# A change to a kernel

A Trainium2 kernel in raw Bass. Each change is traced through the code before it is run; then its result is given, and at the end why.

## The inputs

From the reference program:

~~~python
kernel_name = 'mk_adaln_d1_jaxref_r8_1d7159'
~~~

The reference program's inputs, by name, type and shape:

~~~text
L0_attn_x: float32 [16, 256, 128]
L0_attn_Wq: float32 [128, 128]
L0_attn_Wk: float32 [128, 128]
L0_attn_Wv: float32 [128, 128]
L0_attn_Wo: float32 [128, 128]
L0_ffn_Wqkv: float32 [6, 128, 3072]
L0_ffn_q_scale: float32 [6, 64]
L0_ffn_k_scale: float32 [6, 64]
L0_ffn_Wo: float32 [6, 1024, 128]
L0_ffn_ln_g: float32 [6, 128]
L0_ffn_ln_b: float32 [6, 128]
L0_ffn_W1: float32 [6, 128, 682]
L0_ffn_b1: float32 [6, 682]
L0_ffn_W2: float32 [6, 341, 128]
L0_ffn_b2: float32 [6, 128]
L0_c: float32 [16, 128]
L0_wmod: float32 [128, 768]
~~~

## The kernel

This version passes the check below. Parts that the changes do not touch are left out, as marked.

~~~python
from contextlib import ExitStack
import numpy as np
import concourse.bass as bass
from concourse import mybir
F32 = mybir.dt.float32
BF16 = mybir.dt.bfloat16
ACT = mybir.ActivationFunctionType
ALU = mybir.AluOpType
AX = mybir.AxisListType
P = 128
D = 128
B, S = 16, 256
TPB = S // P
NT = B * TPB
DEPTH = 6
H, DH = 16, 64
INNER = H * DH
PAIRS = H // 2
WIN = 32
WIDE = WIN + P
F = 341
FCH = [(0, 128), (128, 128), (256, 85)]
HPC = 8
CH = HPC * DH
KQ = 4
AT = NT + 1
YT = NT + 2
ST = NT * PAIRS + 2
OT = 2 * NT + 1
FT = 4
NF = NT // FT
MASKED = -1.0e25
EPS = 1e-5
RMS_SCALE = float(D) ** -0.5
POOL_SETUP = 9
QK_SCALE = 8.0
ATT1_SCALE = float(D) ** -0.5
CR = 2
CHUNK_COL = [0, INNER, CH, INNER + CH, 2 * INNER, 2 * INNER + CH]
def build(nc, a_x, a_wq, a_wk, a_wv, a_wo, f_wqkv, f_qs, f_ks, f_wo, f_g, f_b, f_w1, f_b1, f_w2, f_b2,
          c_in, wmod, ident_in, masks_in, center_in, rope_in, out):
    with ExitStack() as ctx:
        def sb(name, shape, dt=F32):
            return ctx.enter_context(nc.sbuf_tensor(name, shape, dt))
        def sem(name):
            return ctx.enter_context(nc.semaphore(name))
        bank = [ctx.enter_context(nc.psum_tensor(f"bank{i}", [P, 512], F32)) for i in range(8)]
        ident = sb("ident", [P, P])
        identb = sb("identb", [P, P], BF16)
        mask_f = sb("mask_f", [P, P + WIDE + P])
# ... lines 51 to 102 left out
        w2 = sb("w2", [P, 3, D])
        lng = sb("lng", [P, 1])
        lnb = sb("lnb", [P, 1])
        lnb_l = sb("lnb_l", [P, P])
        b1r = sb("b1r", [P, 2 * F])
        b2r = sb("b2r", [P, D])
        bias1 = sb("bias1", [P, 2 * F])
        xs = sb("xs", [P, D])
        yT = sb("yT", [P, 2, P + 1])
        sq = sb("sq", [P, 2, CH])
        rc = sb("rc", [P, 2, CH])
        rs = sb("rs", [P, 2, CH])
        rsum = sb("rsum", [P, 2, CH])
        rot = sb("rot", [P, CH])
        n2 = sb("n2", [P, KQ, HPC])
        n2g = sb("n2g", [P, KQ, HPC])
        rn = sb("rn", [P, 2, KQ, HPC])
        qT = sb("qT", [P, 2, 2, PAIRS, P])
        kTe = sb("kTe", [P, PAIRS, P])
        kTo = sb("kTo", [P, PAIRS, WIDE])
        v = sb("v", [P, 2, INNER])
        vt = sb("vt", [WIN, INNER])
        nmax = sb("nmax", [P, 2, 2])
        shift = sb("shift", [P, 2, 2])
        psm = sb("psm", [P, 2, 2])
        pinv = sb("pinv", [P, 2, 2])
# ... lines 129 to 137 left out
        rsf = sb("rsf", [P, 2, FT])
        ha = sb("ha", [P, 2, F])
        hg = sb("hg", [P, 2, F])
        gg = sb("gg", [P, 2, F])
        hm = sb("hm", [P, 2, F])
        hT = sb("hT", [P, 2, 3 * P])
# ... lines 144 to 146 left out
        x_full = sem("x_full")
# ... lines 148 to 150 left out
        rsum_done, guard_done, rn_done, rot_done = (sem(n) for n in ("rsum_done", "guard_done", "rn_done", "rot_done"))
        rot_turned, t_copied, v_done = (sem(n) for n in ("rot_turned", "t_copied", "v_done"))
# ... lines 153 to 159 left out
        f_xs, f_xT, f_yT, f_yc, f_ss, f_var, f_rstd = (
            sem(n) for n in ("f_xs", "f_xT", "f_yT", "f_yc", "f_ss", "f_var", "f_rstd"))
        f_h, f_hb, f_gelu, f_hm, f_hT, f_hTc, f_z = (
            sem(n) for n in ("f_h", "f_hb", "f_gelu", "f_hm", "f_hT", "f_hTc", "f_z"))
        scaled, gated = sem("scaled"), sem("gated")
        G = [bank[0], bank[1]]
        T = bank[2]
        SIM = [bank[3], bank[4]]
        PT = bank[5]
        O = bank[6]
        Z = bank[7]
        FH = [(bank[5], bank[6]), (bank[0], bank[1])]
        FT_B, FYC, FHT, FZ = bank[2], bank[3], bank[4], bank[7]
        N_CONST, N_ATTN, N_FFN = 12, 4, 7
        DA, AA, PA, GA = 26, 12, 7, 4
        def settle(eng):
            eng.wait_ge(pool_setup, POOL_SETUP)
        block = ctx.enter_context(nc.Block())
        @block.sync
        def _(sp):
            x_dram = a_x.rearrange("b (t p) d -> p (b t) d", p=P)
            o_dram = out.rearrange("b (t p) d -> p (b t) d", p=P)
            for dst, src in ((crow[:], c_in), (ident[:], ident_in), (wmod_s[:], wmod), (mask_f[:], masks_in),
                             (w1q[:], a_wq), (w1k[:], a_wk), (w1v[:], a_wv), (w1o[:], a_wo),
                             (center[:], center_in), (rope[:], rope_in)):
                sp.dma_start(dst, src).then_inc(const_in, 16)
            for i in range(2):
                half = slice(i * NT // 2, (i + 1) * NT // 2)
                sp.dma_start(x1[:, half, :], x_dram[:, half, :]).then_inc(const_in, 16)
            with sp.Fori(0, DEPTH) as L:
# ... lines 190 to 193 left out
                sp.dma_start(wo[:], f_wo[bass.ds(L, 1)].rearrange("l (c p) n -> p (l c) n", p=P)).then_inc(attn_w_in, 16)
                sp.dma_start(scales[:, 0, :], f_ks[bass.ds(L, 1)].to_broadcast([P, DH])).then_inc(attn_w_in, 16)
                sp.dma_start(scales[:, 1, :], f_qs[bass.ds(L, 1)].to_broadcast([P, DH])).then_inc(attn_w_in, 16)
                sp.wait_ge(x_full, (L + 1) * B)
                sp.dma_start(w1[:], f_w1[bass.ds(L, 1)].rearrange("l p n -> p (l n)")).then_inc(ffn_w_in, 16)
                sp.dma_start(w2[:, 0:2, :], f_w2[bass.ds(L, 1), 0:2 * P].rearrange("l (c p) n -> p (l c) n", p=P)).then_inc(ffn_w_in, 16)
                sp.dma_start(w2[0:F - 2 * P, 2, :], f_w2[bass.ds(L, 1), 2 * P:F].rearrange("l p n -> p (l n)")).then_inc(ffn_w_in, 16)
                sp.dma_start(lng[:], f_g[bass.ds(L, 1)].rearrange("l p -> p l")).then_inc(ffn_w_in, 16)
                sp.dma_start(lnb[:], f_b[bass.ds(L, 1)].rearrange("l p -> p l")).then_inc(ffn_w_in, 16)
# ... lines 203 to 214 left out
        def _(pool):
            for s in (xs_ready, rsum_done, guard_done, rn_done, rot_done, f_var, f_rstd, f_hm):
                pool.sem_inc(s, CR)
            nc.gpsimd.memset(neg_half[:], -0.5).then_inc(pool_setup, 1)
            nc.gpsimd.memset(eps[:], EPS).then_inc(pool_setup, 1)
            nc.gpsimd.memset(x[:, 0, :], 0.0).then_inc(pool_setup, 1)
            nc.gpsimd.memset(x[:, NT + 1:, :], 0.0).then_inc(pool_setup, 1)
            nc.gpsimd.memset(oT[:], 0.0).then_inc(pool_setup, 1)
            nc.gpsimd.memset(yTf[:, :, :, 0:1], 0.0).then_inc(pool_setup, 1)
            nc.gpsimd.memset(yT[:, :, 0:1], 0.0).then_inc(pool_setup, 1)
            pool.wait_ge(pool_setup, POOL_SETUP - 2)
            nc.gpsimd.memset(qT[0:DH, :, 1], 0.0).then_inc(pool_setup, 1)
            pool.wait_ge(pool_setup, POOL_SETUP - 1)
            nc.gpsimd.memset(qT[DH:P, :, 0], 0.0).then_inc(pool_setup, 1)
            pool.wait_ge(pool_setup, POOL_SETUP)
            with pool.Fori(0, B) as b:
                for half in range(2):
                    pool.wait_ge(m_act, b * AA + (3, AA)[half])
                    nc.gpsimd.tensor_tensor(var1[:], ssq[:], eps[:, 0:TPB], ALU.add).then_inc(m_pool, 1)
                    pool.wait_ge(m_pool, b * GA + (2 * half + 1))
                    nc.gpsimd.tensor_tensor(rstd[:], var1[:], neg_half[:, 0:TPB], ALU.pow).then_inc(m_pool, 1)
            def load_x(tile):
                nc.gpsimd.tensor_copy(xs[:], x[:, tile, :].rearrange("p a d -> p (a d)")).then_inc(xs_ready, 1)
            def rotary_sum(a, c):
                n = a * KQ + c
                pool.wait_ge(prod_done, n + (1 + CR))
                if c % 2 == 0:
                    pool.wait_ge(rot_turned, n + (CR - 1))
                nc.gpsimd.tensor_tensor(rsum[:, c % 2, :], rc[:, c % 2, :], rs[:, c % 2, :], ALU.add).then_inc(rsum_done, 1)
            def norm_factor(a, c, par):
                settle(pool)
                pool.wait_ge(red_done, a * KQ + (c + 1 + CR))
                done = a * KQ + (c + (0 if c % 2 else 2) + CR)
                nc.gpsimd.tensor_scalar(n2g[:, c, :], n2[:, c, :], 1e-24, None, ALU.max).then_inc(guard_done, 1)
                pool.wait_ge(guard_done, done)
                nc.gpsimd.tensor_tensor(rn[:, par, c, :], n2g[:, c, :], neg_half[:], ALU.pow).then_inc(rn_done, 1)
            def rotate(a, following, par):
                for c in (0, 2):
                    rotary_sum(a, c)
                    if c == 0:
                        load_x(following)
                    rotary_sum(a, c + 1)
                    norm_factor(a, c + 1, par)
                    pool.wait_ge(rn_done, a * KQ + (c + 1 + CR))
                    pool.wait_ge(rot_turned, a * KQ + (c + CR))
                    nc.gpsimd.tensor_tensor(
                        rot[:].rearrange("p (h d) -> p h d", d=DH),
                        rsum[:, 1, :].rearrange("p (h d) -> p h d", d=DH),
                        rn[:, par, c + 1, :, None].to_broadcast([P, HPC, DH]), ALU.mult).then_inc(rot_done, 1)
                    norm_factor(a, c, par)
            with pool.Fori(0, DEPTH) as L:
                pool.wait_ge(attn_w_in, (L + 1) * (16 * N_ATTN))
                pool.wait_ge(x_full, (L + 1) * B)
                for i in range(4):
                    s = scales[:, i // 2, :].rearrange("p (x d) -> p x d", x=2)
                    if i % 2:
                        s = s[:, ::-1, :]
                    for t in range(TPB):
                        nc.gpsimd.tensor_tensor(
                            tables[:, i, t, :].rearrange("p (x d) -> p x d", x=2),
                            rope[:, i, t, :].rearrange("p (x d) -> p x d", x=2), s, ALU.mult).then_inc(tables_done, 1)
                load_x(bass.ds(1, 1))
                rotate(L * AT, bass.ds(2, 1), 0)
# ... lines 278 to 280 left out
                def rstd_ffn(k, slot):
                    pool.wait_ge(f_ss, k * FT + (FT + CR))
                    nc.gpsimd.tensor_tensor(vaf[:], ssf[:], eps[:, 0:FT], ALU.add).then_inc(f_var, 1)
                    pool.wait_ge(f_var, k + (1 + CR))
                    nc.gpsimd.tensor_tensor(rsf[:, slot, :], vaf[:], neg_half[:, 0:FT], ALU.pow).then_inc(f_rstd, 1)
                rstd_ffn(L * (NF + 1), 0)
                with pool.Fori(0, NF // 2) as f:
                    for slot in range(2):
                        k = L * (NF + 1) + f * 2 + slot
                        m = (L * NF + f * 2 + slot) * FT
                        for i in range(FT):
                            pool.wait_ge(f_gelu, m + (i + 1 + CR))
                            pool.wait_ge(f_hT, m + (i - 1 + CR))
                            nc.gpsimd.tensor_tensor(hm[:, i % 2, :], ha[:, i % 2, :], gg[:, i % 2, :], ALU.mult).then_inc(f_hm, 1)
                            if i == 1:
                                rstd_ffn(k + 1, 1 - slot)
        @block.scalar
        def _(act):
# ... lines 299 to 327 left out
            def exps(e, g, s, par):
                N = WIDE if par else P
                act.wait_ge(shift_done, e + (s + 1 + CR))
                act.wait_ge(pt_done, g + (s - 1 + CR))
                slot = s % 2
                for h in range(2):
                    c, col = (0 if s < 4 else 2), (2 * s + h) % HPC
                    last = nc.scalar.activation(pr[:, slot, h, 0:N], SIM[slot][:, h * N:(h + 1) * N], ACT.Exp,
                                                scale=rn[:, par, c, col:col + 1], bias=shift[:, slot, h:h + 1],
                                                accum_out=psm[:, slot, h:h + 1])
                last.then_inc(exp_done, 1)
            def pt_copy(g, s, par):
                act.wait_ge(pt_done, g + (s + 1 + CR))
                act.wait_ge(pv_done, g + (s - 1 + CR))
                n = 2 * P + (2 * WIN if par else 0)
                nc.scalar.activation(pT[:, s % 2, 0:n], PT[:, 0:n], ACT.Copy).then_inc(pt_copied, 1)
            def o_copy(pairs, u, w, half):
                act.wait_ge(pv_done, pairs + CR)
                act.wait_ge(wo_done, w + ((0 if half else 1) + CR))
                nc.scalar.activation(oT[:, 4 * half:4 * half + 4, :], O[:].rearrange("p (c t) -> p c t", c=4),
                                     ACT.Copy).then_inc(o_copied, 1)
            def y_copy(y, par):
                if par:
                    act.wait_ge(xT_done, y + (1 + CR))
                    act.wait_ge(yT_ready, y + CR)
                    nc.scalar.activation(yT[64:P, 1, 0:1], yT[64:P, 0, P:P + 1], ACT.Copy)
                else:
                    act.wait_ge(xT_done, y + (1 + CR))
                nc.scalar.activation(yT[0:64, par, 0:P], T[0:64, 0:P], ACT.Copy)
                nc.scalar.activation(yT[64:P, par, 1:P + 1], T[64:P, 0:P], ACT.Copy).then_inc(yT_ready, 1)
            def square(a, c):
                act.wait_ge(chunk_done, a * 6 + (c + 1 + CR))
                act.wait_ge(red_done, a * KQ + (c - 1 + CR))
                nc.scalar.activation(sq[:, c % 2, :], G[c % 2][:], ACT.Square).then_inc(sq_done, 1)
            def t_copy(a, c, par):
# ... lines 363 to 371 left out
                else:
                    dst = kTe[:, half, :]
                nc.scalar.activation(dst, src, ACT.Copy).then_inc(t_copied, 1)
            def v_copy(a, c, par):
                act.wait_ge(chunk_done, a * 6 + (KQ + c + 1 + CR))
                nc.scalar.activation(v[:, par, c * CH:(c + 1) * CH], G[c % 2][:], ACT.Copy).then_inc(v_done, 1)
            def tile(e, b, a, y, w, u, par, batch):
                g = b * PAIRS
# ... lines 380 to 413 left out
            with act.Fori(0, DEPTH) as L:
# ... lines 415 to 434 left out
                def front(k, slot):
                    act.wait_ge(f_xT, k + (1 + CR))
                    turned = FT_B[:].rearrange("p (b t) -> p b t", b=FT // TPB)
                    nc.scalar.activation(yTf[0:64, slot, :, 0:S], turned[0:64], ACT.Copy)
                    nc.scalar.activation(yTf[64:P, slot, :, 1:S + 1], turned[64:P], ACT.Copy).then_inc(f_yT, 1)
                def squares(k):
                    act.wait_ge(f_yc, k + (1 + CR))
                    for i in range(FT):
                        nc.scalar.activation(sqf[:, i, :], FYC[:, i * P:(i + 1) * P], ACT.Square, scale=RMS_SCALE,
                                             accum_out=ssf[:, i:i + 1]).then_inc(f_ss, 1)
                front(L * (NF + 1), 0)
                squares(L * (NF + 1))
                with act.Fori(0, NF // 2) as f:
                    for slot in range(2):
                        k = L * (NF + 1) + f * 2 + slot
                        m = (L * NF + f * 2 + slot) * FT
                        for i in range(FT + 1):
                            if i < FT:
                                act.wait_ge(f_hb, m + (i + 1 + CR))
                                act.wait_ge(f_hm, m + (i - 1 + CR))
                                nc.scalar.activation(gg[:, i % 2, :], hg[:, i % 2, :], ACT.Gelu).then_inc(f_gelu, 1)
                            if i >= 1:
                                act.wait_ge(f_hT, m + (i + CR))
                                nc.scalar.activation(hT[:, (i - 1) % 2, :], FHT[:, 0:3 * P], ACT.Copy).then_inc(f_hTc, 1)
                            if i == 0:
                                front(k + 1, 1 - slot)
                            if i == 1:
                                squares(k + 1)
        @block.vector
        def _(dve):
            for s in (red_done, prod_done, max_done, shift_done, inv_done, norm_done, x_upd, w1g_done, bias_done, f_xs, f_hb):
# ... lines 466 to 468 left out
            dve.wait_ge(const_in, 16 * N_CONST)
            nc.vector.tensor_copy(identb[:], ident[:]).then_inc(dve_setup, 1)
            nc.vector.tensor_copy(masks[:], mask_f[:]).then_inc(dve_setup, 1)
            dve.wait_ge(pe_setup, 1)
            nc.vector.tensor_copy(cT[:], bank[0][:, 0:B]).then_inc(dve_setup, 1)
            dve.wait_ge(act_setup, 1)
            nc.vector.tensor_scalar(cden[:], csig[:], 1.0, None, ALU.add).then_inc(dve_setup, 1)
            dve.wait_ge(dve_setup, 12)
            nc.vector.reciprocal(cinv[:], cden[:]).then_inc(dve_setup, 1)
            dve.wait_ge(dve_setup, 13)
            nc.vector.tensor_tensor(csilu[:], cT[:], cinv[:], ALU.mult).then_inc(dve_setup, 1)
            dve.wait_ge(dve_setup, 14)
            with dve.Fori(0, B) as b:
                tiles = bass.ds(b * TPB, TPB)
                stream = bass.ds(b * TPB + 1, TPB)
                at = b * DA
                def centred(first, src):
                    nc.vector.tensor_reduce(tsum[:], src, AX.X, ALU.add).then_inc(m_dve, 1)
                    dve.wait_ge(m_dve, at + first)
                    nc.vector.tensor_scalar(nmean[:], tsum[:], -1.0 / D, None, ALU.mult).then_inc(m_dve, 1)
                    dve.wait_ge(m_dve, at + (first + 1))
                    nc.vector.tensor_tensor(xc[:], src, nmean[:, :, None].to_broadcast([P, TPB, D]),
                                            ALU.add).then_inc(m_dve, 1)
                nc.vector.tensor_copy(cb_l[:], csilu[:, bass.ds(b, 1)].to_broadcast([P, P])).then_inc(m_dve, 1)
                centred(2, x1[:, tiles, :])
                dve.wait_ge(m_act, b * AA + 1)
                nc.vector.tensor_scalar(mod[:, 1::3, :], mod[:, 1::3, :], 1.0, None, ALU.add)
                nc.vector.tensor_scalar(gate_pos[:], mod[:, 2::3, :], 0.25, None, ALU.max).then_inc(m_dve, 1)
                nc.vector.tensor_scalar(gate_sign[:], mod[:, 2::3, :], 0.0, 2.0, ALU.is_ge, ALU.mult).then_inc(m_dve, 1)
                dve.wait_ge(m_dve, at + 5)
                nc.vector.scalar_tensor_tensor(out=gate_abs[:], in0=mod[:, 2::3, :], scalar=-1.0, in1=gate_pos[:],
                                               op0=ALU.mult, op1=ALU.max).then_inc(m_dve, 1)
                dve.wait_ge(m_dve, at + 7)
                nc.vector.scalar_tensor_tensor(out=ga[:], in0=gate_sign[:, 0, :], scalar=-1.0, in1=gate_abs[:, 0, :],
                                               op0=ALU.add, op1=ALU.mult).then_inc(m_dve, 1)
                nc.vector.scalar_tensor_tensor(out=gb[:, bass.ds(b, 1), :].rearrange("p a d -> p (a d)"), in0=gate_sign[:, 1, :],
                                               scalar=-1.0, in1=gate_abs[:, 1, :], op0=ALU.add, op1=ALU.mult).then_inc(m_dve, 1)
                dve.wait_ge(m_pool, b * GA + 2)
                for t in range(TPB):
                    nc.vector.scalar_tensor_tensor(out=h1[:, t, :], in0=xc[:, t, :], scalar=rstd[:, t:t + 1], in1=mod[:, 1, :],
                                                   op0=ALU.mult, op1=ALU.mult).then_inc(m_dve, 1)
                dve.wait_ge(m_dve, at + 11)
                nc.vector.tensor_tensor(h1s[:], h1[:], mod[:, 0:1, :].to_broadcast([P, TPB, D]), ALU.add).then_inc(m_dve, 1)
                dve.wait_ge(m_pe, b * PA + 3)
                nc.vector.tensor_copy(v1[:], bank[5][:, 0:S].rearrange("p (t d) -> p t d", t=TPB)).then_inc(m_dve, 1)
                dve.wait_ge(m_pe, b * PA + 4)
                nc.vector.tensor_reduce(nm1[:, 0:1], bank[6][:, 0:P], AX.X, ALU.max, negate=True).then_inc(m_dve, 1)
                nc.vector.tensor_reduce(nm1[:, 1:2], bank[6][:, P:P + S], AX.X, ALU.max, negate=True).then_inc(m_dve, 1)
                dve.wait_ge(m_dve, at + 15)
                nc.vector.tensor_scalar(nms1[:], nm1[:], ATT1_SCALE, None, ALU.mult).then_inc(m_dve, 1)
                dve.wait_ge(m_act, b * AA + 8)
                nc.vector.reciprocal(rin1[:], sum1[:]).then_inc(m_dve, 1)
                dve.wait_ge(m_dve, at + 17)
                nc.vector.tensor_scalar(p1[:, 0:P], p1[:, 0:P], rin1[:, 0:1], None, ALU.mult).then_inc(m_dve, 1)
                nc.vector.tensor_scalar(p1[:, P:P + S], p1[:, P:P + S], rin1[:, 1:2], None, ALU.mult).then_inc(m_dve, 1)
                dve.wait_ge(m_pe, b * PA + 7)
                nc.vector.tensor_tensor(att1[:], bank[1][:, 0:S].rearrange("p (t d) -> p t d", t=TPB),
                                        ga[:, None, :].to_broadcast([P, TPB, D]), ALU.mult).then_inc(m_dve, 1)
                dve.wait_ge(m_dve, at + 20)
                nc.vector.tensor_tensor(xn[:], x1[:, tiles, :], att1[:], ALU.add).then_inc(m_dve, 1)
                dve.wait_ge(m_dve, at + 21)
                centred(22, xn[:])
                nc.vector.tensor_copy(x1[:, tiles, :], xn[:])
                dve.wait_ge(m_pool, b * GA + 4)
                for t in range(TPB):
                    nc.vector.scalar_tensor_tensor(out=h1[:, t, :], in0=xc[:, t, :], scalar=rstd[:, t:t + 1], in1=mod[:, 4, :],
                                                   op0=ALU.mult, op1=ALU.mult).then_inc(m_dve, 1)
                dve.wait_ge(m_dve, at + 26)
                nc.vector.tensor_tensor(x[:, stream, :], h1[:], mod[:, 3:4, :].to_broadcast([P, TPB, D]), ALU.add).then_inc(x_full, 1)
            def products(a, c, par):
                dve.wait_ge(sq_done, a * KQ + (c + 1 + CR))
                dve.wait_ge(rsum_done, a * KQ + (c - 1 + CR))
                slot, which = c % 2, 2 - 2 * (c % 2)
                nc.vector.tensor_tensor(rc[:, slot, :].rearrange("p (h d) -> p h d", d=DH),
                                        G[slot][:].rearrange("p (h d) -> p h d", d=DH),
                                        tables[:, which, par:par + 1, :].to_broadcast([P, HPC, DH]), ALU.mult)
                nc.vector.tensor_tensor(
                    rs[:, slot, :].rearrange("p (h x d) -> p h x d", x=2, d=DH // 2),
                    G[slot][:].rearrange("p (h x d) -> p h x d", x=2, d=DH // 2)[:, :, ::-1, :],
                    tables[:, which + 1, par:par + 1, :].to_broadcast([P, HPC, DH]).rearrange("p h (x d) -> p h x d", x=2),
                    ALU.mult).then_inc(prod_done, 1)
            def norms(a, c):
                dve.wait_ge(sq_done, a * KQ + (c + 1 + CR))
                nc.vector.tensor_reduce(n2[:, c, :], sq[:, c % 2, :].rearrange("p (h d) -> p h d", d=DH), AX.X,
                                        ALU.add).then_inc(red_done, 1)
            def maxima(e, s, par):
                N = WIDE if par else P
                dve.wait_ge(sims_done, e + (s + 1 + CR))
                nc.vector.tensor_reduce(nmax[:, s % 2, :], SIM[s % 2][:, 0:2 * N].rearrange("p (h n) -> p h n", h=2), AX.X,
                                        ALU.max, negate=True).then_inc(max_done, 1)
            def shifts(e, a, s, par):
                dve.wait_ge(max_done, e + (s + 1 + CR))
                if s % 4 == 0:
                    dve.wait_ge(rn_done, a * KQ + ((4 if s else 2) + CR))
                c, col = (0 if s < 4 else 2), (2 * s) % HPC
                nc.vector.tensor_tensor(shift[:, s % 2, :], nmax[:, s % 2, :], rn[:, par, c, col:col + 2],
                                        ALU.mult).then_inc(shift_done, 1)
            def inverses(e, s):
                dve.wait_ge(exp_done, e + (s + 1 + CR))
                nc.vector.reciprocal(pinv[:, s % 2, :], psm[:, s % 2, :]).then_inc(inv_done, 1)
            def normalise(e, s, par):
                N = WIDE if par else P
                slot = s % 2
                dve.wait_ge(inv_done, e + (s + 1 + CR))
                for h in range(2):
                    last = nc.vector.tensor_scalar(pr[:, slot, h, 0:N], pr[:, slot, h, 0:N], pinv[:, slot, h:h + 1], None, ALU.mult)
                last.then_inc(norm_done, 1)
            def update(w, at):
                dve.wait_ge(wo_done, w + (1 + CR))
                xt = x[:, at, :].rearrange("p a d -> p (a d)")
                nc.vector.tensor_tensor(xt, Z[:, 0:D], xt, ALU.add).then_inc(x_upd, 1)
            def tile(e, a, w, par, at):
                nxt = 1 - par
                chunk_of = {1: 0, 2: 1, 4: 2, 5: 3}
# ... lines 583 to 595 left out
            with dve.Fori(0, DEPTH) as L:
# ... lines 597 to 610 left out
                normalise(L * ST + NT * PAIRS, 1, 0)
                update(L * (NT + 1) + NT, bass.ds(NT, 1))
                dve.wait_ge(ffn_w_in, (L + 1) * (16 * N_FFN))
                nc.vector.tensor_scalar(w1g[:], w1[:], lng[:, 0:1], None, ALU.mult)
                nc.vector.tensor_copy(lnb_l[:], lnb[:, 0:1].to_broadcast([P, P])).then_inc(w1g_done, 1)
                dve.wait_ge(x_upd, (L + 1) * (NT + 1) + CR)
                dve.wait_ge(bias_mm, L + (1 + CR))
                nc.vector.tensor_tensor(bias1[:, 0:F], bank[5][:, 0:F], b1r[:, 0:F], ALU.add)
                nc.vector.tensor_tensor(bias1[:, F:2 * F], bank[6][:, 0:F], b1r[:, F:2 * F], ALU.add).then_inc(bias_done, 1)
                def front(k, slot, at):
                    nc.vector.tensor_tensor(xbf[:, slot], x[:, at, :], b2r[:, None, :].to_broadcast([P, FT, D]), ALU.add)
                    nc.vector.tensor_copy(xsf[:], x[:, at, :]).then_inc(f_xs, 1)
                front(L * (NF + 1), 0, bass.ds(1, FT))
                with dve.Fori(0, NF // 2) as f:
                    for slot in range(2):
                        k = L * (NF + 1) + f * 2 + slot
                        r = L * NF + f * 2 + slot
                        dve.wait_ge(f_xT, k + (1 + CR))
                        dve.wait_ge(x_full, (L + 1) * B + (f * 2 + slot) * 2)
                        front(k + 1, 1 - slot, bass.ds((f * 2 + slot + 1) * FT + 1, FT))
                        dve.wait_ge(f_rstd, k + (1 + CR))
                        for i in range(FT):
                            dve.wait_ge(f_h, r * FT + (i + 1 + CR))
                            dve.wait_ge(f_hm, r * FT + (i - 1 + CR))
                            ba, bg = FH[i % 2]
                            nc.vector.scalar_tensor_tensor(out=hg[:, i % 2, :], in0=bg[:, 0:F], scalar=rsf[:, slot, i:i + 1],
                                                           in1=bias1[:, F:2 * F], op0=ALU.mult, op1=ALU.add)
                            nc.vector.scalar_tensor_tensor(out=ha[:, i % 2, :], in0=ba[:, 0:F], scalar=rsf[:, slot, i:i + 1],
                                                           in1=bias1[:, 0:F], op0=ALU.mult, op1=ALU.add).then_inc(f_hb, 1)
                        dve.wait_ge(f_z, r + (1 + CR))
                        dve.wait_ge(f_xs, k + (1 + CR))
                        nc.vector.tensor_tensor(x[:, bass.ds((f * 2 + slot) * FT + 1, FT), :], FZ[:].rearrange("p (t d) -> p t d", t=FT),
                                                xbf[:, slot], ALU.add).then_inc(x_full, 2)
            dve.wait_ge(x_full, (DEPTH + 1) * B)
            for i in range(4):
                xv = x[:, 1 + i * NT // 4:1 + (i + 1) * NT // 4, :].rearrange("p (b t) d -> p b t d", t=TPB)
                nc.vector.tensor_tensor(xv, xv, gb[:, i * B // 4:(i + 1) * B // 4, None, :].to_broadcast([P, B // 4, TPB, D]),
                                        ALU.mult).then_inc(scaled, 1)
            for i in range(4):
                part = slice(i * NT // 4, (i + 1) * NT // 4)
                xo = x[:, 1 + i * NT // 4:1 + (i + 1) * NT // 4, :]
                dve.wait_ge(scaled, i + 1)
                nc.vector.tensor_tensor(xo, xo, x1[:, part, :], ALU.add).then_inc(gated, 1)
        @block.tensor
        def _(pe):
# ... lines 656 to 661 left out
            pe.wait_ge(pool_setup, POOL_SETUP)
            nc.tensor.transpose(bank[0][:, 0:B], crow[:], ident[0:B, 0:B]).then_inc(pe_setup, 1)
            with pe.Fori(0, B) as b:
                pe.wait_ge(m_dve, b * DA + 1)
                mm(bank[0][:, 0:3 * D], cb_l[:], wmod_s[:, 0:3 * D], start=True, stop=True)
                mm(bank[1][:, 0:3 * D], cb_l[:], wmod_s[:, 3 * D:6 * D], start=True, stop=True).then_inc(m_pe, 1)
                pe.wait_ge(m_dve, b * DA + 12)
                for t in range(TPB):
# ... lines 670 to 690 left out
                mm(bank[0][:, P:S], v1[:, 0, :], p1T[:, P:2 * P], start=True, stop=False)
                mm(bank[0][:, P:S], v1[:, 1, :], p1T[:, 2 * P:3 * P], start=False, stop=True).then_inc(m_pe, 1)
                pe.wait_ge(m_act, b * AA + 10)
                for t in range(TPB):
                    last = mm(bank[1][:, t * D:(t + 1) * D], o1T[:, t * P:(t + 1) * P], w1o[:], start=True, stop=True)
                last.then_inc(m_pe, 1)
            def x_turn(y):
                pe.wait_ge(xs_ready, y + (1 + CR))
                nc.tensor.transpose(T[:, 0:P], xs[:], ident[:]).then_inc(xT_done, 1)
            def chunk(a, y, c, par):
                if c == 0:
                    pe.wait_ge(yT_ready, y + (1 + CR))
                if c < 2:
                    pe.wait_ge(v_done, a * 2 + (c - 1 + CR))
                else:
                    pe.wait_ge(prod_done, a * KQ + (c - 1 + CR))
                mm(G[c % 2][:], yT[:, par, 0:P], wqkv[:, CHUNK_COL[c]:CHUNK_COL[c] + CH],
                   start=True, stop=True).then_inc(chunk_done, 1)
            def turn(a, c):
                if c % 2 == 0:
                    pe.wait_ge(rsum_done, a * KQ + (c + 1 + CR))
                    src = rsum[:, 0, :]
                else:
                    pe.wait_ge(rot_done, a * 2 + (c // 2 + 1 + CR))
                    src = rot[:]
                for i in range(4):
                    last = nc.tensor.transpose(T[:, i * P:(i + 1) * P], src[:, i * P:(i + 1) * P], ident[:])
                last.then_inc(rot_turned, 1)
            def sims(e, a, s, par, batch):
                if s == 0:
                    pe.wait_ge(t_copied, a * KQ + (2 + CR))
                    if par:
                        pe.wait_ge(ktail_done, batch + (1 + CR))
                if s == 4:
                    pe.wait_ge(t_copied, a * KQ + (4 + CR))
                pe.wait_ge(exp_done, e + (s - 1 + CR))
                N = WIDE if par else P
                kT, mask = (kTo, mask_odd) if par else (kTe, mask_even)
                bk = SIM[s % 2]
                mm(bk[:, 0:2 * N].rearrange("p (h n) -> p h n", h=2), identb[:], mask[:, None, :].to_broadcast([P, 2, N]),
                   start=True, stop=False, skip_group_check=True)
                for h in range(2):
                    last = mm(bk[:, h * N:(h + 1) * N], qT[:, par, h, s, :], kT[:, s, :], start=False, stop=(h == 1),
                              skip_group_check=True)
                last.then_inc(sims_done, 1)
            def p_turn(e, g, s, par):
                pe.wait_ge(norm_done, e + (s + 1 + CR))
                pe.wait_ge(pt_copied, g + (s + CR))
                slot = s % 2
                own = WIN if par else 0
                for h in range(2):
                    last = nc.tensor.transpose(PT[:, h * P:(h + 1) * P], pr[:, slot, h, own:own + P], ident[:])
                if par:
                    for h in range(2):
                        last = nc.tensor.transpose(PT[0:WIN, 2 * P + h * WIN:2 * P + (h + 1) * WIN], pr[0:WIN, slot, h, 0:WIN],
                                                   ident[0:WIN, 0:WIN])
                last.then_inc(pt_done, 1)
# ... lines 748 to 767 left out
            def project(u, w):
                pe.wait_ge(o_copied, u + (1 + CR))
                pe.wait_ge(x_upd, w + CR)
                for c in range(PAIRS):
                    last = mm(Z[:, 0:D], oT[:, c, :], wo[:, c, :], start=(c == 0), stop=(c == PAIRS - 1))
                last.then_inc(wo_done, 1)
            def tile(e, b, a, y, w, u, par, batch):
                g = b * PAIRS
                nxt = 1 - par
                chunk_of = {0: 0, 1: 1, 3: 2, 4: 3, 6: 4, 7: 5}
                for s in range(PAIRS):
                    if s + 2 < PAIRS:
                        sims(e, a - 1, s + 2, par, batch)
                    if s == 5:
                        pe.wait_ge(t_copied, a * KQ + (1 + CR))
                        turn(a, 1)
                    if s in chunk_of:
                        chunk(a, y, chunk_of[s], nxt)
                    p_turn(e, g, s, par)
                    if s + 2 >= PAIRS:
                        sims(e + PAIRS, a, s + 2 - PAIRS, nxt, batch)
                    if s == 0:
                        pe.wait_ge(t_copied, a * KQ + (CR - 1))
                        turn(a - 1, 3)
                    if s == 3:
                        pe.wait_ge(t_copied, a * KQ + CR)
                        x_turn(y + 1)
                    if s == 4:
                        pe.wait_ge(yT_ready, y + (2 + CR))
                        turn(a, 0)
                    if s == 7:
                        pe.wait_ge(t_copied, a * KQ + (2 + CR))
                        turn(a, 2)
                    if s >= 1:
                        outputs(g, a - 1, u, s - 1, par, batch)
                    if s == 2:
                        project(u, w)
                outputs(g, a - 1, u, PAIRS - 1, par, batch)
            with pe.Fori(0, DEPTH) as L:
                pe.wait_ge(x_full, (L + 1) * B)
                pe.wait_ge(attn_w_in, (L + 1) * (16 * N_ATTN))
                x_turn(L * YT)
                for c in range(6):
                    chunk(L * AT, L * YT, c, 0)
                turn(L * AT, 0)
                pe.wait_ge(t_copied, L * (AT * KQ) + (1 + CR))
                turn(L * AT, 1)
                pe.wait_ge(t_copied, L * (AT * KQ) + (2 + CR))
                x_turn(L * YT + 1)
                pe.wait_ge(yT_ready, L * YT + (2 + CR))
# ... lines 818 to 820 left out
                with pe.Fori(0, B) as j:
                    for par in range(2):
                        t = j * 2 + par
                        tile(L * ST + t * PAIRS, L * NT + t, L * AT + t + 1, L * YT + t + 1, L * (NT + 1) + t, L * OT + t * 2, par,
                             L * B + j)
                pe.wait_ge(t_copied, (L + 1) * (AT * KQ) + (CR - 1))
                turn(L * AT + NT, 3)
                project((L + 1) * OT - 1, L * (NT + 1) + NT)
                pe.wait_ge(x_upd, (L + 1) * (NT + 1) + CR)
                pe.wait_ge(exp_done, (L + 1) * ST + CR)
                pe.wait_ge(v_done, (L + 1) * (2 * AT) + CR)
                pe.wait_ge(t_copied, (L + 1) * (KQ * AT) + CR)
                pe.wait_ge(w1g_done, L + (1 + CR))
                for i in range(2):
# ... lines 835 to 841 left out
                def x_turns(k):
                    pe.wait_ge(f_xs, k + (1 + CR))
                    for i in range(FT):
                        last = nc.tensor.transpose(FT_B[:, i * P:(i + 1) * P], xsf[:, i, :], ident[:])
                    last.then_inc(f_xT, 1)
                def centred_rows(k, slot):
                    pe.wait_ge(f_yT, k + (1 + CR))
                    pe.wait_ge(f_ss, k * FT + CR)
                    for i in range(FT):
                        last = mm(FYC[:, i * P:(i + 1) * P], yTf[:, slot, i // TPB, (i % TPB) * P:(i % TPB + 1) * P], center[:],
                                  start=True, stop=True)
                    last.then_inc(f_yc, 1)
                def hidden(m, slot, i):
                    pe.wait_ge(f_hb, m + (i - 1 + CR))
                    for half in (1, 0):
                        last = mm(FH[i % 2][half][:, 0:F], yTf[:, slot, i // TPB, (i % TPB) * P:(i % TPB + 1) * P],
                                  w1c[:, half * F:(half + 1) * F], start=True, stop=True)
                    last.then_inc(f_h, 1)
                x_turns(L * (NF + 1))
                centred_rows(L * (NF + 1), 0)
                with pe.Fori(0, NF // 2) as f:
                    for slot in range(2):
                        k = L * (NF + 1) + f * 2 + slot
                        m = (L * NF + f * 2 + slot) * FT
                        hidden(m, slot, 0)
                        hidden(m, slot, 1)
                        x_turns(k + 1)
                        for i in range(FT):
                            pe.wait_ge(f_hm, m + (i + 1 + CR))
                            pe.wait_ge(f_hTc, m + (i + CR))
                            for c, (at, size) in enumerate(FCH):
                                last = nc.tensor.transpose(FHT[0:size, c * P:(c + 1) * P], hm[:, i % 2, at:at + size], ident[:])
                            last.then_inc(f_hT, 1)
                            if i + 2 < FT:
                                hidden(m, slot, i + 2)
                            if i == 0:
                                centred_rows(k + 1, 1 - slot)
                            pe.wait_ge(f_hTc, m + (i + 1 + CR))
                            if i == 0:
                                pe.wait_ge(x_full, (L + 1) * B + (f * 2 + slot) * 2)
                            for c, (at, size) in enumerate(FCH):
                                last = mm(FZ[:, i * D:(i + 1) * D], hT[0:size, i % 2, c * P:(c + 1) * P], w2[0:size, c, :],
                                          start=(c == 0), stop=(c == 2))
                        last.then_inc(f_z, 1)
def _constants():
    f32 = np.float32
    ident = np.eye(P, dtype=f32)
    q = np.arange(P)[:, None]
    even = np.arange(P)[None, :]
    odd = np.arange(WIDE)[None, :] - WIN
    band = lambda k: np.where((k > q) | (k < q - WIN), f32(MASKED), f32(0))
    masks = np.concatenate([band(even), band(odd), np.where(even > q, f32(MASKED), f32(0))], 1).astype(f32)
    center = (ident - f32(1.0 / D)).astype(f32)
    half = np.arange(0, DH, 2, dtype=f32)
    inv_freq = f32(1.0) / np.power(f32(10000.0), half / f32(DH), dtype=f32)
    t = np.arange(S, dtype=f32)
    freqs = t[:, None] * inv_freq[None, :]
    freqs = np.concatenate([freqs, freqs], -1)
    base = (half + f32(0.4 * DH)) / f32(1.4 * DH)
    power = (t - f32(S // 2)) / f32(WIN // 2)
    scale = np.power(base[None, :], power[:, None], dtype=f32)
    scale = np.concatenate([scale, scale], -1)
    sign = np.where(np.arange(DH) < DH // 2, f32(-1), f32(1))
    cos, sin = np.cos(freqs).astype(f32), np.sin(freqs).astype(f32) * sign
    inv = f32(1.0) / scale
    rope = np.stack([cos * inv, sin * inv, cos * scale * f32(QK_SCALE), sin * scale * f32(QK_SCALE)], 0)
    rope = rope.reshape(4, TPB, P, DH).transpose(2, 0, 1, 3)
    return {"ident": ident, "masks": masks, "center": center, "rope": np.ascontiguousarray(rope.astype(f32))}
_INS = ['L0_attn_x', 'L0_attn_Wq', 'L0_attn_Wk', 'L0_attn_Wv', 'L0_attn_Wo', 'L0_ffn_Wqkv', 'L0_ffn_q_scale',
        'L0_ffn_k_scale', 'L0_ffn_Wo', 'L0_ffn_ln_g', 'L0_ffn_ln_b', 'L0_ffn_W1', 'L0_ffn_b1', 'L0_ffn_W2',
        'L0_ffn_b2', 'L0_c', 'L0_wmod']
def kernel(**inputs):
# ... lines 914 to 918 left out
    for name, a in named:
        arrays[f"in_{name}"] = a
        args.append(nc.dram_tensor(f"in_{name}", a.shape, mybir.dt.from_np(a.dtype), kind="ExternalInput").ap())
    args.append(nc.dram_tensor("out_0", (B, S, D), F32, kind="ExternalOutput").ap())
# ... lines 923 to 926 left out
~~~

## The check

Each version is built for the chip and then run in the instruction-level simulator with its race detector on. The run must end, and the outputs must be finite and agree with the reference within bounds. A version can fail by a data race, a semaphore race, a deadlock, NaN or inf, wrong values, a read of memory that it has not written, or a refusal by the build. The simulator fills memory that was never written with NaN and refuses most reads of bytes that still belong to an earlier tile. The race detector takes semaphore waits and drains, with what follows from them, as order. Queue order serves between TensorE's matmuls and transposes, except in the row-tile case below; on another engine it does not order a compute instruction's write after an earlier compute instruction's read, whatever the distance. It also counts as data races, when nothing orders them, two engines on one PSUM bank and 32-partition quadrant, reads included; two matmuls from different row tiles of one tiling mode into one bank and quadrant; and two Pool instructions in which different Q7 cores both read or both write the same 16 partitions, the cores being counted from each operand's start partition. A wait on an engine's compute instruction covers its earlier compute instructions. Most reads of SBUF or PSUM bytes last written under another tensor's name are refused, padding included.

## Change 1, to the kernel above

~~~diff
--- before.py
+++ after.py
@@ -35,7 +35,7 @@
 POOL_SETUP = 9
 QK_SCALE = 8.0
 ATT1_SCALE = float(D) ** -0.5
-CR = 2
+CR = 4
 CHUNK_COL = [0, INNER, CH, INNER + CH, 2 * INNER, 2 * INNER + CH]
 def build(nc, a_x, a_wq, a_wk, a_wv, a_wo, f_wqkv, f_qs, f_ks, f_wo, f_g, f_b, f_w1, f_b1, f_w2, f_b2,
           c_in, wmod, ident_in, masks_in, center_in, rope_in, out):
@@ -112,8 +112,9 @@
         sq = sb("sq", [P, 2, CH])
         rc = sb("rc", [P, 2, CH])
         rs = sb("rs", [P, 2, CH])
-        rsum = sb("rsum", [P, 2, CH])
-        rot = sb("rot", [P, CH])
+        rsq = sb("rsq", [P, 2, CH])
+        rsk = sb("rsk", [P, CH])
+        rot = sb("rot", [P, 2, CH])
         n2 = sb("n2", [P, KQ, HPC])
         n2g = sb("n2g", [P, KQ, HPC])
         rn = sb("rn", [P, 2, KQ, HPC])
@@ -239,8 +240,8 @@
                 n = a * KQ + c
                 pool.wait_ge(prod_done, n + (1 + CR))
                 if c % 2 == 0:
-                    pool.wait_ge(rot_turned, n + (CR - 1))
-                nc.gpsimd.tensor_tensor(rsum[:, c % 2, :], rc[:, c % 2, :], rs[:, c % 2, :], ALU.add).then_inc(rsum_done, 1)
+                    pool.wait_ge(rot_turned, n + (CR - 3))
+                nc.gpsimd.tensor_tensor(rsk[:] if c % 2 else rsq[:, c // 2, :], rc[:, c % 2, :], rs[:, c % 2, :], ALU.add).then_inc(rsum_done, 1)
             def norm_factor(a, c, par):
                 settle(pool)
                 pool.wait_ge(red_done, a * KQ + (c + 1 + CR))
@@ -256,10 +257,10 @@
                     rotary_sum(a, c + 1)
                     norm_factor(a, c + 1, par)
                     pool.wait_ge(rn_done, a * KQ + (c + 1 + CR))
-                    pool.wait_ge(rot_turned, a * KQ + (c + CR))
+                    pool.wait_ge(rot_turned, a * KQ + (c - 2 + CR))
                     nc.gpsimd.tensor_tensor(
-                        rot[:].rearrange("p (h d) -> p h d", d=DH),
-                        rsum[:, 1, :].rearrange("p (h d) -> p h d", d=DH),
+                        rot[:, c // 2, :].rearrange("p (h d) -> p h d", d=DH),
+                        rsk[:].rearrange("p (h d) -> p h d", d=DH),
                         rn[:, par, c + 1, :, None].to_broadcast([P, HPC, DH]), ALU.mult).then_inc(rot_done, 1)
                     norm_factor(a, c, par)
             with pool.Fori(0, DEPTH) as L:
@@ -620,7 +621,18 @@
                 def front(k, slot, at):
                     nc.vector.tensor_tensor(xbf[:, slot], x[:, at, :], b2r[:, None, :].to_broadcast([P, FT, D]), ALU.add)
                     nc.vector.tensor_copy(xsf[:], x[:, at, :]).then_inc(f_xs, 1)
+                def biased(n, k, slot, i):
+                    if i == 0:
+                        dve.wait_ge(f_rstd, k + (1 + CR))
+                    dve.wait_ge(f_h, L * (NT + 2) + n + (1 + CR))
+                    dve.wait_ge(f_hm, L * NT + n + (CR - 1))
+                    ba, bg = FH[i % 2]
+                    nc.vector.scalar_tensor_tensor(out=hg[:, i % 2, :], in0=bg[:, 0:F], scalar=rsf[:, slot, i:i + 1],
+                                                   in1=bias1[:, F:2 * F], op0=ALU.mult, op1=ALU.add)
+                    nc.vector.scalar_tensor_tensor(out=ha[:, i % 2, :], in0=ba[:, 0:F], scalar=rsf[:, slot, i:i + 1],
+                                                   in1=bias1[:, 0:F], op0=ALU.mult, op1=ALU.add).then_inc(f_hb, 1)
                 front(L * (NF + 1), 0, bass.ds(1, FT))
+                biased(0, L * (NF + 1), 0, 0)
                 with dve.Fori(0, NF // 2) as f:
                     for slot in range(2):
                         k = L * (NF + 1) + f * 2 + slot
@@ -628,15 +640,12 @@
                         dve.wait_ge(f_xT, k + (1 + CR))
                         dve.wait_ge(x_full, (L + 1) * B + (f * 2 + slot) * 2)
                         front(k + 1, 1 - slot, bass.ds((f * 2 + slot + 1) * FT + 1, FT))
-                        dve.wait_ge(f_rstd, k + (1 + CR))
-                        for i in range(FT):
-                            dve.wait_ge(f_h, r * FT + (i + 1 + CR))
-                            dve.wait_ge(f_hm, r * FT + (i - 1 + CR))
-                            ba, bg = FH[i % 2]
-                            nc.vector.scalar_tensor_tensor(out=hg[:, i % 2, :], in0=bg[:, 0:F], scalar=rsf[:, slot, i:i + 1],
-                                                           in1=bias1[:, F:2 * F], op0=ALU.mult, op1=ALU.add)
-                            nc.vector.scalar_tensor_tensor(out=ha[:, i % 2, :], in0=ba[:, 0:F], scalar=rsf[:, slot, i:i + 1],
-                                                           in1=bias1[:, 0:F], op0=ALU.mult, op1=ALU.add).then_inc(f_hb, 1)
+                        for i in range(1, FT + 1):
+                            n = (f * 2 + slot) * FT + i
+                            if i < FT:
+                                biased(n, k, slot, i)
+                            else:
+                                biased(n, k + 1, 1 - slot, 0)
                         dve.wait_ge(f_z, r + (1 + CR))
                         dve.wait_ge(f_xs, k + (1 + CR))
                         nc.vector.tensor_tensor(x[:, bass.ds((f * 2 + slot) * FT + 1, FT), :], FZ[:].rearrange("p (t d) -> p t d", t=FT),
@@ -709,10 +718,10 @@
             def turn(a, c):
                 if c % 2 == 0:
                     pe.wait_ge(rsum_done, a * KQ + (c + 1 + CR))
-                    src = rsum[:, 0, :]
+                    src = rsq[:, c // 2, :]
                 else:
                     pe.wait_ge(rot_done, a * 2 + (c // 2 + 1 + CR))
-                    src = rot[:]
+                    src = rot[:, c // 2, :]
                 for i in range(4):
                     last = nc.tensor.transpose(T[:, i * P:(i + 1) * P], src[:, i * P:(i + 1) * P], ident[:])
                 last.then_inc(rot_turned, 1)
@@ -778,9 +787,6 @@
                 for s in range(PAIRS):
                     if s + 2 < PAIRS:
                         sims(e, a - 1, s + 2, par, batch)
-                    if s == 5:
-                        pe.wait_ge(t_copied, a * KQ + (1 + CR))
-                        turn(a, 1)
                     if s in chunk_of:
                         chunk(a, y, chunk_of[s], nxt)
                     p_turn(e, g, s, par)
@@ -795,6 +801,9 @@
                     if s == 4:
                         pe.wait_ge(yT_ready, y + (2 + CR))
                         turn(a, 0)
+                    if s == 5:
+                        pe.wait_ge(t_copied, a * KQ + (1 + CR))
+                        turn(a, 1)
                     if s == 7:
                         pe.wait_ge(t_copied, a * KQ + (2 + CR))
                         turn(a, 2)
@@ -851,38 +860,49 @@
                         last = mm(FYC[:, i * P:(i + 1) * P], yTf[:, slot, i // TPB, (i % TPB) * P:(i % TPB + 1) * P], center[:],
                                   start=True, stop=True)
                     last.then_inc(f_yc, 1)
-                def hidden(m, slot, i):
-                    pe.wait_ge(f_hb, m + (i - 1 + CR))
+                def hidden(n, slot, i):
+                    pe.wait_ge(f_hb, L * (NT + 1) + n + (CR - 1))
                     for half in (1, 0):
                         last = mm(FH[i % 2][half][:, 0:F], yTf[:, slot, i // TPB, (i % TPB) * P:(i % TPB + 1) * P],
                                   w1c[:, half * F:(half + 1) * F], start=True, stop=True)
                     last.then_inc(f_h, 1)
+                def hidden_turn(m, i):
+                    pe.wait_ge(f_hm, m + (i + 1 + CR))
+                    pe.wait_ge(f_hTc, m + (i + CR))
+                    for c, (at, size) in enumerate(FCH):
+                        last = nc.tensor.transpose(FHT[0:size, c * P:(c + 1) * P], hm[:, i % 2, at:at + size], ident[:])
+                    last.then_inc(f_hT, 1)
+                def down(m, i):
+                    pe.wait_ge(f_hTc, m + (i + 1 + CR))
+                    for c, (at, size) in enumerate(FCH):
+                        last = mm(FZ[:, i * D:(i + 1) * D], hT[0:size, i % 2, c * P:(c + 1) * P], w2[0:size, c, :],
+                                  start=(c == 0), stop=(c == 2))
+                    return last
                 x_turns(L * (NF + 1))
                 centred_rows(L * (NF + 1), 0)
+                pe.wait_ge(f_hb, L * (NT + 1) + CR)
+                hidden(0, 0, 0)
+                hidden(1, 0, 1)
                 with pe.Fori(0, NF // 2) as f:
                     for slot in range(2):
                         k = L * (NF + 1) + f * 2 + slot
                         m = (L * NF + f * 2 + slot) * FT
-                        hidden(m, slot, 0)
-                        hidden(m, slot, 1)
+                        n = (f * 2 + slot) * FT
+                        hidden_turn(m, 0)
                         x_turns(k + 1)
-                        for i in range(FT):
-                            pe.wait_ge(f_hm, m + (i + 1 + CR))
-                            pe.wait_ge(f_hTc, m + (i + CR))
-                            for c, (at, size) in enumerate(FCH):
-                                last = nc.tensor.transpose(FHT[0:size, c * P:(c + 1) * P], hm[:, i % 2, at:at + size], ident[:])
-                            last.then_inc(f_hT, 1)
-                            if i + 2 < FT:
-                                hidden(m, slot, i + 2)
-                            if i == 0:
-                                centred_rows(k + 1, 1 - slot)
-                            pe.wait_ge(f_hTc, m + (i + 1 + CR))
-                            if i == 0:
-                                pe.wait_ge(x_full, (L + 1) * B + (f * 2 + slot) * 2)
-                            for c, (at, size) in enumerate(FCH):
-                                last = mm(FZ[:, i * D:(i + 1) * D], hT[0:size, i % 2, c * P:(c + 1) * P], w2[0:size, c, :],
-                                          start=(c == 0), stop=(c == 2))
-                        last.then_inc(f_z, 1)
+                        hidden(n + 2, slot, 2)
+                        hidden_turn(m, 1)
+                        centred_rows(k + 1, 1 - slot)
+                        hidden(n + 3, slot, 3)
+                        pe.wait_ge(x_full, (L + 1) * B + (f * 2 + slot) * 2)
+                        down(m, 0)
+                        hidden_turn(m, 2)
+                        hidden(n + 4, 1 - slot, 0)
+                        down(m, 1)
+                        hidden_turn(m, 3)
+                        down(m, 2)
+                        hidden(n + 5, 1 - slot, 1)
+                        down(m, 3).then_inc(f_z, 1)
 def _constants():
     f32 = np.float32
     ident = np.eye(P, dtype=f32)
~~~

### Trace

**Step 1, hunks in order.**
- `CR` goes 2 → 4: the pre-increment and every offset built on it.
- SBUF: `rsum`, `rot [P, CH]` become `rsq [P,2,CH]`, `rsk [P,CH]`, `rot [P,2,CH]`, 4 KiB more per partition.
- Pool `rotary_sum`: output `rsk` or `rsq[c // 2]`, `rot_turned` offset CR-1 → CR-3.
- Pool `rotate`: `rot[:, c // 2]`, `rot_turned` offset c+CR → c-2+CR.
- DVE: new `biased(n, k, slot, i)`, one call before the loop, then n = 1..NT inside. Touches `f_h`, `f_hm`, `f_rstd`, `f_hb`, `hg`, `ha`, banks 5, 6, 0, 1.
- PE `turn`: new sources.
- PE `tile`: `turn(a, 1)` moves behind `p_turn` at s = 5.
- PE FFN: `hidden` renumbered and two ahead, with `hidden_turn` and `down` split out.
- No hunk touches the scalar block.

**Step 2, CR.** Pool does `pool.sem_inc(s, CR)`. The lowest new wait is `rot_turned >= n + (CR - 3)` = 1 at n = 0, below the pre-increment 4. The DVE, ACT and PE pre-increment lines are left out (wholly or partly), so nothing is concluded from them.

**Step 3, rsq.** Does `rotary_sum(a, c)` overwrite `rsq[c // 2]` before its reader is done? The last reader is `turn(a-1, c)`, after which `rot_turned` = CR + 4(a-1) + c + 1 = 4a + c + CR - 3. The wait is exactly that. For a = 1, c = 2: value 4 + 2 + 1 = 7, after turn(0,2) 4 + 3 = 7. Closed by that wait.

**Step 4, rot.** `rot[c // 2]` was last read by `turn(a-1, c+1)`, leaving 4a + c - 2 + CR, which is the wait value. RAW: `rot_done >= a*2 + (c//2 + 1 + CR)` for c = 1 is the first product, for c = 3 the second. Consistent.

**Step 5, rsk.** Pool writes it, Pool reads it in the product, and Pool rewrites it in the next odd sum. Queue order alone does not serve a write after a read. Between product (a,0) and sum (a,3) stands `norm_factor(a, 0)`: its `tensor_scalar` increments `guard_done`, and `pool.wait_ge(guard_done, 4a + 2 + CR)` covers the product. For the RAW, `norm_factor(a, c+1)` has the same kind of wait between the sum and the product.

**Step 6, what else leaned on the stronger `rot_turned` wait?** `load_x` after `rotary_sum(a, 0)` overwrites `xs`, last read by x_turn number a, issued at s = 3 of the previous tile. `turn(a-1, 0)` follows at s = 4 on PE, and the new wait covers it. In the tile loop, `rn[par]` rewrites hang on `red_done`, reached through `chunk(a, c)`, which PE issues after `p_turn` of the previous tile's pair 7 waited for `norm_done`. That path does not use `rot_turned`.

**Step 7, moved turn(a, 1).** It keeps `t_copied >= 4a + 1 + CR`. Could ACT ask for it before exps(5), which `p_turn(5)` needs? The ACT tile order is left out; no claim is made.

**Step 8, FFN counts per layer.** `biased` runs for n = 0 before the loop, then n = (f*2+slot)*4 + 1..4, ending at 7*4 + 4 = 32 = NT. So `f_hb` rises by NT + 1 = 33 per layer. `hidden` runs for n = 0, 1, then n+2..n+5, last 33, so `f_h` rises by NT + 2 = 34. `f_hm`, `f_gelu`, `f_hT` and `f_hTc` still rise by 32.

**Step 9, PE and DVE against these counts.**
- DVE `f_h >= L*(NT+2) + n + 1 + CR`: exact.
- PE `hidden`: `f_hb >= L*(NT+1) + n + (CR-1)`, meaning biased(n-2) is done, which frees the bank pair. Exact.
- DVE `f_hm >= L*NT + n + CR - 1`: product n-2 is done, freeing `ha` and `hg` slot n%2. Exact.
- At the start PE issues hidden(0) and hidden(1) without needing biased(0), so no cycle. biased(0) needs `f_rstd`, produced from centred_rows, already issued.

**Step 10, surplus work.** biased(32) reads banks 5 and 6 from hidden(32), with x slots past NT memset to zero and rstd = eps^-0.5, finite. Next layer PE writes banks 5 and 6 again; the last update on DVE comes after biased(32) and increments `x_full`, for which PE waits at layer start. `yTf[0]` is reread by hidden(32) and hidden(33); next-layer ACT `front` waits for `f_xT`, which covers those.

**Step 11, the remaining consumer of `f_hb`.** ACT, untouched:
`m = (L * NF + f * 2 + slot) * FT`
`act.wait_ge(f_hb, m + (i + 1 + CR))`
then Gelu from `hg[:, i % 2, :]` to `gg`. Here m = 32L + n. After biased(n), `f_hb` stands at 33L + n + 1 + CR.
- L = 0: wait n + 5, value n + 5. Exact, first and middle trips.
- L = 1, n = 0: wait 32 + 1 + 4 = 37. At the end of layer 0, after biased(32), `f_hb` is 4 + 33 = 37. The wait is already met before biased(0) of layer 1, which raises it to 38.
- L = 1, n = 1: wait 38, met by biased(0) and not biased(1).
- L = 5: five behind.

**Step 12, does anything else order Gelu(0) of layer 1 after biased(0) of layer 1?** Before it ACT ran `front` (`f_xT`) and `squares` (`f_yc`). Both come from PE work issued before hidden(0). biased(0) itself waits for `f_rstd`, which follows ACT `squares`, so it comes after those, not before. The other Gelu wait, `f_hm >= 32 + (0 - 1 + 4)` = 35, concerns layer 0 products. So there is no edge from biased(0) to Gelu(0).

**Step 13, the reverse edge.** biased(0) of layer 1 waits `f_hm >= 32 + 0 + 3` = 35, layer 0 products again, and `f_h` for hidden(0). Neither follows from Gelu(0) of layer 1. ACT therefore reads `hg[0]` while DVE writes `hg[0]` with nothing between. The Pool product then waits only on `f_gelu` and `f_hT`, so its read of `ha[0]` against DVE's write is unordered too.

**Step 14, would something stop the run earlier?** Waits that are too low do not block. Layer 0 counts are exact. Stale `hg` would also give wrong numbers, but the detector meets the unordered pair in layer 1 first. The 4 KiB growth is small and the total cannot be formed. New operands are fp32 SBUF, or one-PSUM-input DVE forms as before.

**Step 15, weighing.** The rotary half holds on the printed lines. The FFN half changes the per-layer rate of `f_hb` to 33 while ACT still counts 32. From the second layer Gelu reads `hg` unordered with DVE's write, on every schedule. Forecast: a data race on `hg`, then `ha`, between ScalarE or Pool and VectorE, with wrong values behind it.

Verdict before the run: it fails with a data race (chance of passing: 3 in 100).

### Result

The version failed with a data race.

~~~text
RaceCondition: Single-core race (core 0)
WRITE(hg) without proper synchronization with prior op READ(hg) which is Activation instruction #3006, but this WRITE is only synchronized with Activation instructions through #3005.
Prior Instruction I-1136 : ACT Activation wait:S[f_hm]>=R[Activation_tmp_1133] out=[dt.float32@gg_set:[[682, 128], [1, 341]]] in=[dt.float32@hg_set:[[682, 128], [1, 341]], 0, 1, 0] func=ActivationFunctionType.Gelu  update:S[f_gelu]++1
Current Instruction I-1812 : DVE TensorScalarPtr wait:S[f_hm]>=R[DVE_tmp_1809] out=[dt.float32@hg_set:[[682, 128], [1, 341]]] in=[dt.float32@bank6_set:[[512, 128], [1, 341]], dt.float32@rsf_set:[[8, 128], [1, 1]], dt.float32@bias1_set+341:[[682, 128], [1, 341]]] op0=AluOpType.mult reverse0=False op1=AluOpType.add reverse1=False apply_transpose=False is_tensor_scalar_addr=False is_scalar_tensor_tensor=True is_tensor_tensor_scan=False negate_second_output=False 
~~~

## Trying a fix

Steps 11 to 13 found this: ACT counts 32 `f_hb` increments per layer against DVE's 33. Activation #3006 (I-1136) is likely Gelu(0) of layer 1 reading `hg[0]`. I-1812 is then biased(0), ordered only through #3005, the last `squares`. ACT's wait must gain `L`.

~~~diff
--- before.py
+++ after.py
@@ -452,5 +452,5 @@
                         for i in range(FT + 1):
                             if i < FT:
-                                act.wait_ge(f_hb, m + (i + 1 + CR))
+                                act.wait_ge(f_hb, m + L + (i + 1 + CR))
                                 act.wait_ge(f_hm, m + (i - 1 + CR))
                                 nc.scalar.activation(gg[:, i % 2, :], hg[:, i % 2, :], ACT.Gelu).then_inc(f_gelu, 1)
~~~

With m = 32L + n, the wait becomes 33L + n + i + 1 + CR, exactly the count after the matching `biased`, so Gelu reads `hg` after its write. `f_gelu` and `f_hm` then order the rewrites of `ha` and `hg`. No cycle appears, since no `biased` waits for its own Gelu. No space is added. The risk is a fault in later layers or a left-out wait on `f_h` or `f_hb`; layer 0 already ran cleanly. Chance of passing: 91 in 100.

The patched version passed the check.

The run confirms that the added `L` closes the race on `hg`, and that no other fault the check sees lies in the later layers; it was not run on a chip. The patch cures the fault: it supplies the missing order from `biased` to Gelu and gives up no overlap and no part of the change. Which Gelu and which `biased` the message names is still a likely reading, since some ScalarE lines are left out.

## Why change 1 failed

A semaphore wait orders a read after its write only if its count cannot be reached before that write's increment. The Trainium skill's architecture page says that engines run in parallel and synchronise only through semaphores, so on a chip Gelu could also read stale `hg`. On the likely reading, the message names a write after a read because Gelu ran before the `biased` that it should have waited for, and that `biased` waits for nothing which follows this Gelu. Before the change DVE raised `f_hb` by 32 a layer, the stride by which ScalarE counts, so its wait was exact in every layer.

The trace in hindsight. The forecast of the trace was right, and steps 11 to 13 decided it.

Step 6 is false for the first two rotations of a layer, a = 0 and a = 1 at L = 0: "issued at s = 3 of the previous tile". `x_turn(L * YT)` and `x_turn(L * YT + 1)` both stand before the tile loop, the second after `turn(L * AT, 0)`, so the `rot_turned` wait covers neither. What covers them is `prod_done`: `chunk` with c = 0 at the same a waits for `yT_ready` of that turn.

Step 13's second race, Pool reading `ha`, goes with the same repair, since `f_gelu` then follows the right `f_hb`. Steps 2 and 7 leave left-out lines open. The patched version's pass settles them, and the rotary half, for the simulator only.

To carry over. When a software-pipelined loop gains an extra increment per outer trip, list every wait on that semaphore in every engine block, untouched ones included, and recompute its per-trip stride at the second outer trip.
